# A change to a kernel

A Trainium2 kernel in raw Bass. Each change is traced through the code before it is run; then its result is given, and at the end why.

## The inputs

From the reference program:

~~~python
kernel_name = 'mk_seq_postln_d2_jaxref_r8_ea76f7'
~~~

The reference program's inputs, by name, type and shape:

~~~text
L0_attn_inputs: float32 [4, 512, 128]
L0_attn_ln_gamma: float32 [128]
L0_attn_ln_beta: float32 [128]
L0_attn_Wq: float32 [16, 16]
L0_attn_bq: float32 [16]
L0_attn_Wk: float32 [16, 16]
L0_attn_bk: float32 [16]
L0_attn_Wv: float32 [16, 16]
L0_attn_bv: float32 [16]
L0_attn_Wp: float32 [16, 16]
L0_attn_u_bias: float32 [8, 16]
L0_attn_v_bias: float32 [8, 16]
L0_attn_Wo: float32 [128, 128]
L0_attn_bo: float32 [128]
L0_ffn_rms_w: float32 [128]
L0_ffn_gate_w: float32 [8, 128]
L0_ffn_W1: float32 [8, 128, 512]
L0_ffn_b1: float32 [8, 512]
L0_ffn_W2: float32 [8, 512, 128]
L0_ffn_b2: float32 [8, 128]
L1_attn_W_in: float32 [128, 512]
L1_attn_b_in: float32 [512]
L1_attn_conv_w: float32 [256, 1, 3]
L1_attn_conv_b: float32 [256]
L1_attn_Wa: float32 [256, 256]
L1_attn_ba: float32 [256]
L1_attn_Wb: float32 [256, 256]
L1_attn_bb: float32 [256]
L1_attn_Wc: float32 [256, 256]
L1_attn_bc: float32 [256]
L1_attn_Wo: float32 [256, 128]
L1_attn_bo: float32 [128]
L1_attn_gamma: float32 [128]
L1_attn_beta: float32 [128]
L1_ffn_router_w: float32 [128, 14]
L1_ffn_w1: float32 [14, 128, 256]
L1_ffn_b1: float32 [14, 256]
L1_ffn_w2: float32 [14, 256, 128]
L1_ffn_b2: float32 [14, 128]
~~~

## The kernel

This version passes the check below. Parts that the changes do not touch are left out, as marked.

~~~python
from contextlib import ExitStack
import numpy as np
import concourse.bass as bass
from concourse import mybir
from concourse.alu_op_type import AluOpType as ALU
F32 = mybir.dt.float32
I32 = mybir.dt.int32
U32 = mybir.dt.uint32
ACT = mybir.ActivationFunctionType
AX = mybir.AxisListType
P = 128
B, S, D = 4, 512, 128
TB = S // P
NTOK = B * TB
H, DH = 8, 16
HG = 4
NG = H // HG
SCALE = float(D) ** -0.5
E0, F0 = 8, 512
E1, F1 = 14, 256
INNER = 256
NC = INNER // P
RING = 3
HP = 32
STEPS = B * NG * 2 * TB
def slot_tiles(experts):
    most = (B * S + experts * (P - 1)) // P
    return -(-most // RING) * RING
# ... lines 29 to 31 left out
def columns(fields):
    at, out = 0, {}
    for name, width in fields:
        out[name] = (at, width)
        at += width
    return out, at
FIELDS_A = [("ident", P), ("tri", P), ("wq", P), ("wk0", P), ("wk1", P), ("wv", 2 * D), ("m1_0", P), ("m2_0", P),
            ("m1_1", P), ("m2_1", P), ("wp", P), ("pem", H), ("gamma", 1), ("beta", 1), ("bq", 1), ("v", 1),
            ("pmask", 2), ("bk0", 1), ("bk1", 1), ("u0", 1), ("u1", 1), ("v0", 1), ("v1", 1), ("bv", 2 * D), ("bo", D),
            ("wo0", D), ("wo1", D)]
FIELDS_T = [("cos0", S), ("cos1", S), ("sin0", S), ("sin1", S), ("ka0", S), ("ka1", S), ("kb0", S), ("kb1", S)]
FIELDS_E = [("upper", P), ("ones", P), ("rms", D), ("gate", E0),
            ("rev0", NTOK * E0), ("run0", NTOK * E0), ("thr0", NTOK * E0), ("slot0", NT0 * E0)]
FIELDS_R = [("bo1", D), ("gamma1", 1), ("beta1", 1), ("win", 2 * INNER), ("bin", 2 * NC), ("cw", NC * 3), ("cb", NC),
            ("wa", NC * INNER), ("wb", NC * INNER), ("wc", NC * INNER), ("ba", NC), ("bb", NC), ("bc", NC),
            ("wo1", NC * D), ("router", E1),
            ("rev1", NTOK * E1), ("run1", NTOK * E1), ("thr1", NTOK * E1), ("slot1", NT1 * E1)]
FIELDS_B = FIELDS_E + FIELDS_R
COL_A, WIDE_A = columns(FIELDS_A)
COL_T, WIDE_T = columns(FIELDS_T)
COL_B, WIDE_B = columns(FIELDS_E)
COL_R, WIDE_R = columns(FIELDS_R)
def plan_attention():
    jobs, plan = [], []
    def put(event):
        if event[0] == "job":
            jobs.append(event[1:])
            plan.append(("job", len(jobs) - 1))
        else:
            plan.append(event)
    per = NG * 2 * TB
    later = {}
    def at(step, *events):
        later.setdefault(step, []).extend(events)
    for e in (("kd", 0), ("stats", 0), ("job", "pem", 0), ("job", "wqT", 0), ("job", "fold", 0), ("normz", 0), ("job", "bias", 0), ("job", "zT", 0),
              ("job", "k", 0, 0), ("kb", 0, 0), ("job", "t1", 0, 0), ("job", "t2", 0, 0), ("q", 0, 0), ("job", "corr", 0)):
        put(e)
    for i in range(TB):
        put(("delta", 0, i))
    at(0, ("job", "v", 0), ("job", "k", 0, 1), ("kb", 0, 1))
    at(1, ("job", "t1", 0, 1))
    at(2, ("job", "t2", 0, 1), ("q", 0, 1))
    for b in range(1, B):
        base = per * (b - 1)
        at(base, ("stats", b))
        at(base + 1, ("normz", b))
        at(base + 3, ("job", "zT", b))
        at(base + 4, ("job", "k", b, 0), ("kb", b, 0))
        at(base + 5, ("job", "k", b, 1), ("kb", b, 1))
        at(base + 6, ("job", "v", b))
        at(base + 7, ("job", "t1", b, 0))
        at(base + 8, ("job", "t2", b, 0), ("q", b, 0))
        at(base + 9, ("job", "corr", b))
        at(base + 10, ("job", "t1", b, 1))
        at(base + 11, ("job", "t2", b, 1), ("q", b, 1))
    for m in range(1, B * NG):
        for i in range(TB):
            at(8 * m + i - 5, ("delta", m, i))
    for b in range(B):
        base = per * b
        at(base + 11, ("ctx", 2 * b))
        at(base + 12, ("job", "ctxT", 2 * b))
        at(base + 19, ("ctx", 2 * b + 1))
        at(base + 20, ("job", "ctxT", 2 * b + 1))
        at(base + 21, ("job", "cxT", b))
        at(base + 22, ("job", "out", b))
        at(base + 23, ("post", b))
        at(base + 24, ("post2", b))
        at(base + 25, ("rms", b))
        at(base + 26, ("job", "xT", b))
        at(base + 28, ("job", "logits", b))
    plan += [("score", 0), ("exp", 0, 0), ("exp", 0, 1), ("score", 1)]
    for s in range(STEPS + 2 * per):
        if s < STEPS:
            plan.append(("turn", s, 0))
        if s + 1 < STEPS:
            plan.append(("exp", s + 1, 0))
        if TB <= s < STEPS + TB:
            plan.append(("values", s // TB - 1, s % TB))
        if s + 2 < STEPS:
            plan.append(("score", s + 2))
        if s < STEPS:
            plan.append(("turn", s, 1))
        if s + 1 < STEPS:
            plan.append(("exp", s + 1, 1))
        for e in later.pop(s, []):
            put(e)
    assert not later, later
    return jobs, plan
def plan_after_experts(l, steps_of=lambda b: [("normed", b)]):
    plan = [("gather", 0), ("gather", 1), ("sum", 0)]
    for b in range(1, B + 1):
        if b + 1 < B:
            plan.append(("gather", b + 1))
        if b < B:
            plan.append(("sum", b))
        plan += steps_of(b - 1)
    return plan
def plan_recurrence():
    head = {0: [("normed", 0)], 1: [("z", 0), ("in", 0), ("normed", 1)],
            2: [("conv", 0), ("normed", 2)], 3: [("normed", 3)]}
    plan = plan_after_experts(0, lambda b: head[b])
    for b in range(B + 1):
        if b + 1 < B:
            plan += [("z", b + 1), ("in", b + 1)]
        if b < B:
            plan += [("u", b)]
        if b >= 1:
            plan += [("out", b - 1)]
        if b < B:
            plan += [("gate", b)]
        if b + 1 < B:
            plan += [("conv", b + 1)]
        if b >= 1:
            plan += [("x3", b - 1), ("router", b - 1)]
# ... lines 147 to 151 left out
def build(nc, x_in, ca_in, ct_in, cb_in, wp0_in, wp1_in, out):
    jobs, plan = plan_attention()
    number = {j: k for k, j in enumerate(jobs)}
    power = {e: k + 1 for k, e in enumerate(e for e in plan if e[0] in ("stats", "post", "rms"))}
# ... lines 156 to 162 left out
    xs = [nc.dram_tensor(f"slots_in_{l}", (n * P, D), F32, kind="Internal").ap() for l, n in ((0, NT0), (1, NT1))]
    ys = [nc.dram_tensor(f"slots_out_{l}", (n * P, D), F32, kind="Internal").ap() for l, n in ((0, NT0), (1, NT1))]
    x_view = x_in.rearrange("b (t p) d -> p (b t) d", p=P)
    out_view = out.rearrange("b (t p) d -> p (b t) d", p=P)
    with ExitStack() as ctx:
        def sb(name, shape, dt=F32):
            return ctx.enter_context(nc.sbuf_tensor(name, shape, dt))
        def sem(name):
            return ctx.enter_context(nc.semaphore(name))
        banks = ctx.enter_context(nc.psum_tensor("banks", [P, 8, 512], F32))
# ... lines 173 to 175 left out
        def A(name, rows=slice(None)):
            at, w = COL_A[name]
            return ca[rows, at:at + w]
        def C(name, a=0, n=None, rows=slice(None)):
            at, w = COL_B[name]
            return cb[rows, at + a:at + a + (w - a if n is None else n)]
        QW = S + 1
        WW = max(WW0, WW1)
        ATT1 = WIDE_T + 6 * NG * S + 2 * NG * QW
        arena1 = sb("arena1", [P, max(ATT1, E1 * WW1 + RING * WW)])
        ct = arena1[:, 0:WIDE_T]
        at = WIDE_T
        def by_batch(width):
            nonlocal at
            v = arena1[:, at:at + 2 * NG * width].rearrange("p (r g q) -> p r g q", r=2, g=NG)
            at += 2 * NG * width
            return v
        ka, kb, qb, qa = by_batch(S), by_batch(S), by_batch(S), by_batch(QW)
        wp1 = arena1[:, 0:E1 * WW1]
        wbuf = arena1[:, E1 * WW1:E1 * WW1 + RING * WW].rearrange("p (r w) -> p r w", r=RING)
        def T(name):
            at, w = COL_T[name]
            return ct[:, at:at + w]
        PJ = S + 2
        REC = NC * (2 * PJ + 5 * S * 2 + 2 * S)
# ... lines 201 to 207 left out
        def R(name, a=0, n=None, rows=slice(None)):
            at, w = COL_R[name]
            return cr2[rows, at + a:at + a + (w - a if n is None else n)]
        xa = sb("xa", [P, NTOK, D])
        xb = sb("xb", [P, NTOK, D])
        xc = sb("xc", [P, NTOK, D])
# ... lines 214 to 222 left out
        corr = sb("corr", [P, 2, TB, H])
        t1 = sb("t1", [P, S])
        t2 = sb("t2", [P, S])
# ... lines 226 to 235 left out
        wqT = t3[:, 0:P]
# ... lines 237 to 241 left out
        mv = sb("mv", [P, 2, TB, 2])
        rstd = sb("rstd", [P, 3, TB])
# ... lines 244 to 262 left out
        def rec(*dims):
            n = int(np.prod(dims))
            v = arena2[:, rec_at[0]:rec_at[0] + n]
            rec_at[0] += n
            names = "abc"[:len(dims)]
            return v.rearrange(f"p ({' '.join(names)}) -> p {' '.join(names)}", **{k: d for k, d in zip(names, dims)})
# ... lines 269 to 277 left out
        s_x = [sem(f"s_xin{k}") for k in range(2)]
        s_ca = sem("s_ca")
        s_ct = sem("s_ct")
        s_cb = sem("s_cb")
# ... lines 282 to 284 left out
        s_z = sem("s_z")
        s_x1 = sem("s_x1")
        s_xn2 = sem("s_xn2")
        s_xbo = sem("s_xbo")
        s_set = sem("s_set")
        s_pow = sem("s_pow")
# ... lines 291 to 301 left out
        s_job = sem("s_job")
        s_outd = sem("s_outd")
# ... lines 304 to 349 left out
        DA, PT, CTX, JOB = bank[4], bank[5], bank[6], bank[7]
        NPAIR = STEPS // TB
        def pair_of(p):
            b, g, hp = p // (2 * NG), p // 2 % NG, p % 2
            return b, g, 2 * hp
# ... lines 355 to 363 left out
        def after(name, *where):
            return done[number[(name, *where)]]
        block = ctx.enter_context(nc.Block())
        @block.sync
        def _(eng):
            eng.dma_start(xa[:, 0:TB, :], x_view[:, 0:TB, :]).then_inc(s_x[0], 16)
            eng.dma_start(ca[:, :], ca_in[:, :]).then_inc(s_ca, 16)
            eng.dma_start(ct, ct_in[:, :]).then_inc(s_ct, 16)
            eng.dma_start(xa[:, TB:, :], x_view[:, TB:, :]).then_inc(s_x[1], 16)
            eng.dma_start(cb[:, :], cb_in[:, 0:WIDE_B]).then_inc(s_cb, 16)
            eng.dma_start(wp0, wp0_in[:, :]).then_inc(s_w0, 16)
            eng.wait_ge(s_set, 3)
# ... lines 376 to 380 left out
                def load(m, r):
                    eng.wait_ge(s_xT[l], m - RING + 1)
                    eng.dma_start(xt[:, r, :], xs[l][bass.ds(m * P, P), :]).then_inc(s_xload[l][r], 16)
                def store(m, r):
                    eng.wait_ge(s_yb[l], m + 1)
                    eng.dma_start(ys[l][bass.ds(m * P, P), :], yb[:, r, :]).then_inc(s_ystore[l][r], 16)
# ... lines 387 to 400 left out
            eng.dma_start(cr2, cb_in[:, WIDE_B:WIDE_B + WIDE_R]).then_inc(s_cr, 16)
            eng.wait_ge(*after("logits", B - 1))
            eng.dma_start(wp1, wp1_in[:, :]).then_inc(s_w1, 16)
            expert_rows(0, NT0)
            expert_rows(1, NT1)
            for b in range(B):
                eng.wait_ge(s_fin, TB * (b + 1))
                eng.dma_start(out_view[:, b * TB:(b + 1) * TB, :], xc[:, b * TB:(b + 1) * TB, :]).then_inc(s_store, 16)
            eng.wait_ge(s_store, 16 * B)
        @block.gpsimd
        def _(eng):
            eng.memset(half[:, :], -0.5).then_inc(s_set, 1)
            eng.memset(zeros[:, :], 0.0).then_inc(s_set, 1)
            eng.memset(xnT[:, S:QW], 0.0).then_inc(s_set, 1)
            eng.memset(qa[:, :, :, S:QW], 0.0).then_inc(s_set, 1)
            eng.memset(vv[:, :, :, :], 0.0).then_inc(s_vset, 1)
            eng.wait_ge(s_vset, 1)
            eng.memset(vv.rearrange("p r t (h d) -> p (r t h) d", h=H)[:, :, DH:DH + 1], 1.0).then_inc(s_vset, 1)
            eng.wait_ge(s_set, 4)
            steps = [0]
            def rsqrt(var, dst, width, scale, eps, need):
                eng.wait_ge(*need)
                if steps[0]:
                    eng.wait_ge(s_gstep, steps[0])
                eng.tensor_scalar(dst, var, scale, eps, ALU.mult, ALU.add).then_inc(s_gstep, 1)
                steps[0] += 1
                eng.wait_ge(s_gstep, steps[0])
                eng.tensor_tensor(dst, dst, half[:, 0:width], ALU.pow).then_inc(s_pow, 1)
            for e in plan:
                kind, b = e[0], e[1]
                if kind == "stats":
                    rsqrt(mv[:, 0, :, 1], rstd[:, 0, :], TB, 1.0, 1e-5, (s_var, variance[e]))
                elif kind == "kd":
                    eng.wait_ge(s_ct, 16)
                    for g in range(NG):
                        eng.tensor_tensor(T(f"kb{g}"), T(f"kb{g}"), T(f"ka{g}"), ALU.subtract).then_inc(s_kd, 1)
                elif kind == "normz":
                    if b:
                        eng.wait_ge(s_job, number[("zT", b - 1)] + 1)
                    eng.wait_ge(s_pow, power[("stats", b)])
                    for t in range(TB):
                        eng.tensor_scalar(z[:, t, :], xa[:, b * TB + t, :], mv[:, 0, t, 0:1], rstd[:, 0, t:t + 1],
                                          ALU.subtract, ALU.mult).then_inc(s_z, 1)
                    eng.wait_ge(s_ca, 16)
                    if b == 1:
                        eng.wait_ge(s_x[1], 16)
                    eng.tensor_tensor(xb[:, b * TB:(b + 1) * TB, :], xa[:, b * TB:(b + 1) * TB, :],
                                      A("bo").unsqueeze(1).broadcast_to([P, TB, D]), ALU.add).then_inc(s_xbo, 1)
                elif kind == "kb":
                    g = e[2]
                    eng.wait_ge(*after("k", b, g))
                    if b >= 2:
                        eng.wait_ge(s_score, (b - 1) * NG * 2 * TB)
                    eng.wait_ge(s_kd, NG)
                    eng.tensor_tensor(kb[:, b % 2, g, :], ka[:, b % 2, g, :], T(f"kb{g}"), ALU.add).then_inc(s_kb, 1)
                elif kind == "q" and b:
                    g, r = e[2], b % 2
                    n = NG * (b - 1) + g
                    eng.wait_ge(*after("t2", b, g))
                    if b >= 2:
                        eng.wait_ge(s_score, (b - 1) * NG * 2 * TB)
                    eng.tensor_tensor(qa[:, r, g, 0:S], t1[:, :], t2[:, :], ALU.add).then_inc(s_qs, 1)
                    eng.wait_ge(s_qs, 3 * n + 1)
                    eng.tensor_scalar(t3[:, :], qa[:, r, g, 1:QW], A("pmask")[:, 0:1], None, ALU.mult).then_inc(s_qs, 1)
                    eng.tensor_scalar(qb[:, r, g, :], qa[:, r, g, 0:S], A("pmask")[:, 1:2], None, ALU.mult)\
                       .then_inc(s_qs, 1)
                    eng.wait_ge(s_qs, 3 * n + 3)
                    eng.tensor_tensor(qb[:, r, g, :], qb[:, r, g, :], t3[:, :], ALU.add).then_inc(s_q, 1)
                elif kind == "delta":
                    m, i = e[1], e[2]
                    b, g = divmod(m, NG)
                    eng.wait_ge(*after("corr", b))
                    if m:
                        eng.wait_ge(s_fixed, 8 * (m - 1) + TB + i + 1)
                    eng.tensor_tensor(delta[:, i, :, :], A("ident").unsqueeze(1).broadcast_to([P, HG, P]),
                                      corr[:, b % 2, i, g * HG:(g + 1) * HG].unsqueeze(2).broadcast_to([P, HG, P]),
                                      ALU.mult).then_inc(s_delta, 1)
                elif kind == "post":
                    rsqrt(mv[:, 1, :, 1], rstd[:, 1, :], TB, 1.0, 1e-5, (s_var, variance[e]))
                elif kind == "post2":
                    eng.wait_ge(s_pow, power[("post", b)])
                    for t in range(TB):
                        eng.tensor_scalar(xb[:, b * TB + t, :], xb[:, b * TB + t, :], mv[:, 1, t, 0:1],
                                          rstd[:, 1, t:t + 1], ALU.subtract, ALU.mult).then_inc(s_x1, 1)
                elif kind == "rms":
                    rsqrt(ssq[:, b * TB:(b + 1) * TB], rstd[:, 2, :], TB, 1.0 / D, 1e-6, (s_sq, TB * (b + 1)))
            nvar = len(variance)
            def move(l, rows_from, ready):
                eng.wait_ge(s_zs, 16 * ((NT0 + NT1) // 3))
                eng.wait_ge(*ready)
                for t in range(NTOK):
                    eng.indirect_dma_start(xs[l][:, :], bass.IndirectOffsetOnAxis(ap=pos[:, t:t + 1], axis=0),
                                           rows_from[:, t, :], None).then_inc(s_disp[l], 16)
                for r in range(RING):
                    eng.wait_ge(s_ystore[l][r], 16 * ((NT0, NT1)[l] // RING))
            def gather(l, b):
                for t in range(b * TB, (b + 1) * TB):
                    eng.indirect_dma_start(xa[:, t, :], None, ys[l][:, :],
                                           bass.IndirectOffsetOnAxis(ap=pos[:, t:t + 1], axis=0))\
                       .then_inc(s_gath[l][b], 16)
            def deviations(l, kind, b, k):
                tiles = slice(b * TB, (b + 1) * TB)
                rsqrt(mva[:, k, tiles, 1], rstda[:, k, tiles], TB, 1.0, 1e-5, (s_var, nvar + place_of[(l, kind, b)]))
            move(0, xc, (s_rt, 4))
            for kind, b in middle:
# ... lines 506 to 512 left out
                elif kind == "u":
                    for c in range(NC):
                        eng.wait_ge(s_uf, NC * b + c + 1)
                        eng.wait_ge(s_rsg, NC * b + c + 1)
                        eng.tensor_tensor(uu[:, r, c, :], uu[:, r, c, :], sg[:, r, c, :], ALU.mult).then_inc(s_u, 1)
                elif kind == "gate":
                    for c in range(NC):
                        eng.wait_ge(s_ract, 3 * (NC * b + c) + 2)
                        eng.tensor_tensor(gb[:, r, c, :], gb[:, r, c, :], uu[:, r, c, :], ALU.mult).then_inc(s_bu, 1)
                elif kind == "scan":
                    for c in range(NC):
                        eng.wait_ge(s_scan, NC * b + c + 1)
                        eng.wait_ge(s_ract, 3 * (NC * b + c) + 3)
                        eng.tensor_tensor(ga[:, r, c, :], ga[:, r, c, :], gc[:, r, c, :], ALU.mult).then_inc(s_cy, 1)
                        eng.wait_ge(s_cy, 2 * (NC * b + c) + 1)
                        eng.tensor_tensor(ga[:, r, c, :], ga[:, r, c, :], uu[:, r, c, :], ALU.add).then_inc(s_cy, 1)
# ... lines 529 to 535 left out
        def _(eng):
            for kind, *w in plan:
                if kind == "exp":
# ... lines 539 to 541 left out
                    if s >= 2:
                        eng.wait_ge(s_pT, 2 * (s - 2) + jj + 1)
                    eng.activation(prob[:, r, :], bank[r], ACT.Exp, bias=nmax[:, s % 2, jj:jj + 1]).then_inc(s_exp, 1)
                elif kind == "turn":
                    s, jj = w
# ... lines 547 to 552 left out
                elif kind == "ctx":
                    m = w[0]
                    eng.wait_ge(s_pv, 2 * TB * (m + 1))
                    if m:
                        eng.wait_ge(s_job, number[("ctxT", m - 1)] + 1)
                    eng.activation(cxr, CTX, ACT.Copy).then_inc(s_cx, 1)
                elif kind == "job" and jobs[w[0]][0] in by_act:
                    k = w[0]
                    name, b = jobs[k]
                    eng.wait_ge(s_job, k + 1)
                    if name == "wqT":
                        eng.activation(wqT, job_bank[k][:, 0:P], ACT.Copy).then_inc(s_outa, 1)
                    elif name == "fold":
                        eng.activation(wo[:, :], bank[4][:, P:2 * P], ACT.Copy).then_inc(s_wo, 1)
                        eng.activation(wt[:, :], job_bank[k], ACT.Copy).then_inc(s_outa, 1)
                    elif name == "zT":
                        if b:
                            eng.wait_ge(s_job, number[("t2", b - 1, NG - 1)] + 1)
                        eng.activation(xnT[:, 0:S], job_bank[k], ACT.Identity, bias=A("beta"), scale=A("gamma"))\
                           .then_inc(s_outa, 1)
                    else:
                        if b:
                            eng.wait_ge(s_job, number[("out", b - 1)] + 1)
                        eng.activation(cxT, job_bank[k], ACT.Copy).then_inc(s_outa, 1)
                elif kind == "rms":
# ... lines 578 to 584 left out
            def router_exp(l, E, need):
                eng.wait_ge(s_rt, need)
                eng.activation(rt[1][:, 0:NTOK * E], rt[0][:, 0:NTOK * E], ACT.Exp).then_inc(s_rte, 1)
            def experts(l, nt, F, func):
                CH = F // P
                def tile(m, r, first):
                    eng.wait_ge(s_h[l], m + 1)
                    if not first:
                        eng.wait_ge(s_y[l], m - (RING - 1))
                    for c in range(CH):
                        eng.activation(hT[:, r, c * P:(c + 1) * P], bank[r][:, c * P:(c + 1) * P], func,
                                       bias=wbuf[:, r, 2 * F + c:2 * F + c + 1]).then_inc(s_act[l], 1)
                for m in range(2 * RING):
                    tile(m, m % RING, m < RING)
# ... lines 599 to 603 left out
            for kind, b in middle:
# ... lines 605 to 619 left out
                elif kind == "conv":
                    for c in range(NC):
                        eng.wait_ge(s_conv, NC * b + c + 1)
                        if b >= 1:
                            eng.wait_ge(s_uf, NC * (b - 1) + c + 1)
                        eng.activation(sc[:, c, :], cv[:, c, :], ACT.Sigmoid, bias=R("cb", c, 1)).then_inc(s_rs, 1)
                elif kind == "gate":
                    for c in range(NC):
                        for q, (dst, f, bias) in enumerate(((ga, ACT.Sigmoid, "ba"), (gb, ACT.Sigmoid, "bb"),
# ... lines 629 to 637 left out
                            eng.activation(dst[:, r, c, :], bank[4 + (3 * (NC * b + c) + q) % 2][:, :], f,
                                           bias=R(bias, c, 1)).then_inc(s_ract, 1)
            router_exp(1, E1, 5)
            experts(1, NT1, F1, ACT.Gelu)
        @block.tensor
        def _(eng):
# ... lines 644 to 646 left out
            for kind, *w in plan:
# ... lines 648 to 663 left out
                    def diagonal(jj):
                        rows = slice(HP * (j0 + jj), HP * (j0 + jj + 1))
                        return eng.matmul(DA[:, jj * P:(jj + 1) * P], qa[rows, r, g, mine], ka[rows, r, g, mine],
                                          start=True, stop=True)
                    def before(jj):
                        rows = slice(HP * (j0 + jj), HP * (j0 + jj + 1))
                        if i:
                            eng.matmul(bank[2 * (s % 2) + jj][:, 0:split], qa[rows, r, g, mine], ka[rows, r, g, 0:split],
                                       start=True, stop=True)
                    def behind(jj):
                        rows = slice(HP * (j0 + jj), HP * (j0 + jj + 1))
                        eng.matmul(bank[2 * (s % 2) + jj][:, split:S], qb[rows, r, g, mine], kb[rows, r, g, split:S],
                                   start=True, stop=True)
# ... lines 677 to 705 left out
                elif kind == "job":
# ... lines 707 to 722 left out
                    elif name == "fold":
                        eng.wait_ge(*after("wqT", 0))
                        for n, m in enumerate(("m1_0", "m2_0", "m1_1", "m2_1")):
                            mm = eng.matmul(bk[:, n * P:(n + 1) * P], wqT, A(m), start=True, stop=True)
                    elif name == "bias":
                        eng.wait_ge(*after("pem", 0))
                        eng.wait_ge(s_v, 5)
                        for n, m in enumerate(("m1_0", "m2_0", "m1_1", "m2_1")):
# ... lines 731 to 733 left out
                    elif name == "zT":
                        eng.wait_ge(s_z, TB * (a[0] + 1))
                        for t in range(TB):
                            mm = eng.transpose(bk[:, t * P:(t + 1) * P], z[:, t, :], ident)
                    elif name == "k":
                        eng.wait_ge(*after("zT", a[0]))
                        mm = eng.matmul(bk, A(f"wk{a[1]}"), xnT[:, 0:S], start=True, stop=True)
                    elif name == "v":
                        eng.wait_ge(*after("zT", a[0]))
                        for t in range(TB):
                            mm = eng.matmul(bk[:, t * D:(t + 1) * D], xnT[:, t * P:(t + 1) * P],
                                            A("wv").rearrange("p (h d) -> p h d", h=H)[:, :, 0:DH],
                                            start=True, stop=True)
                    elif name in ("t1", "t2"):
                        b, g = a
                        eng.wait_ge(*after("zT", b))
                        eng.wait_ge(*after("fold", 0))
                        n = 2 * g + (name == "t2")
                        mm = eng.matmul(bk, wt[:, n * P:(n + 1) * P], xnT[:, 0:S], start=True, stop=True)
                    elif name == "corr":
                        eng.wait_ge(*after("zT", a[0]))
                        eng.wait_ge(*after("bias", 0))
                        eng.wait_ge(s_set, 4)
                        for t in range(TB):
# ... lines 758 to 773 left out
                    elif name == "xT":
                        eng.wait_ge(s_xn2, TB * (a[0] + 1))
                        for t in range(TB):
                            mm = eng.transpose(bk[:, t * P:(t + 1) * P], xc[:, a[0] * TB + t, :], ident)
                    elif name == "logits":
                        eng.wait_ge(*after("xT", a[0]))
                        eng.wait_ge(s_cb, 16)
                        for t in range(TB):
                            mm = eng.matmul(bk[:, t * E0:(t + 1) * E0], xnT2[:, t * P:(t + 1) * P], C("gate"),
                                            start=True, stop=True)
                    mm.then_inc(s_job, 1)
            def counts(l, E):
                eng.wait_ge(s_rt, 4 * l + 2)
                eng.matmul(bank[0][:, 0:NTOK * E], C("upper"), rt[2][:, 0:NTOK * E], start=True, stop=True)\
                   .then_inc(s_rtp, 1)
                eng.matmul(bank[1][:, 0:NTOK * E], C("ones"), rt[2][:, 0:NTOK * E], start=True, stop=True)\
                   .then_inc(s_rtp, 1)
            def experts(l, nt, F):
                CH = F // P
                def transpose(m, r, it):
                    eng.wait_ge(s_xload[l][r], (it + 1) * 16)
                    if not (isinstance(m, int) and m == 0):
                        eng.wait_ge(s_xTs[l], m)
                    eng.transpose(bank[6][:, 0:P], xt[:, r, :], ident).then_inc(s_xT[l], 1)
                def hidden(m, r, first):
                    eng.wait_ge(s_xTs[l], m + 1)
                    eng.wait_ge(s_wb[l], m + 1)
                    if not first:
                        eng.wait_ge(s_act[l], (m - (RING - 1)) * CH)
                    for c in range(CH):
                        mm = eng.matmul(bank[r][:, c * P:(c + 1) * P], wbuf[:, r, c * P:(c + 1) * P], xTs[:, r, :],
                                        start=True, stop=True)
                    mm.then_inc(s_h[l], 1)
                def result(m, r, first):
                    eng.wait_ge(s_act[l], (m + 1) * CH)
                    if not first:
                        eng.wait_ge(s_yb[l], m - (RING - 1))
                    for c in range(CH):
                        mm = eng.matmul(bank[3 + r][:, 0:D], hT[:, r, c * P:(c + 1) * P],
                                        wbuf[:, r, F + c * D:F + (c + 1) * D], start=(c == 0), stop=(c == CH - 1))
                    mm.then_inc(s_y[l], 1)
# ... lines 815 to 883 left out
        def _(eng):
            last = [None]
            tally = {}
            def count(s):
                tally[s.name] = tally.get(s.name, 0) + 1
                last[0] = (s, tally[s.name])
                return s
            def own():
                eng.wait_ge(*last[0])
# ... lines 893 to 896 left out
            for g in range(NG):
                eng.tensor_tensor(col[:, 4 + 2 * g:5 + 2 * g], A(f"u{g}"), A(f"v{g}"), ALU.subtract).then_inc(count(s_v), 1)
            own()
            eng.tensor_copy(colB, col[:, 0:1].broadcast_to([P, P])).then_inc(count(s_v), 1)
            eng.tensor_copy(sel.rearrange("p (j d) -> p j d", j=HG),
                            A("ident").rearrange("p (j d) -> p j d", j=HG)[:, :, 0:DH]).then_inc(count(s_v), 1)
            def stats(rows, half_, sem_out):
                own()
                for t in range(TB):
                    eng.bn_stats(st[:, t, :], rows(t)).then_inc(count(s_v), 1)
                own()
                for t in range(TB):
                    eng.bn_aggr(mv[:, half_, t, :], st[:, t, :]).then_inc(count(sem_out if t == TB - 1 else s_v), 1)
            for kind, *w in plan:
                if kind == "stats":
                    b = w[0]
                    if b < 2:
                        eng.wait_ge(s_x[b], 16)
                    stats(lambda t: xa[:, b * TB + t, :], 0, s_var)
                elif kind == "score":
                    s = w[0]
                    p, i = divmod(s, TB)
                    b, g, j0 = pair_of(p)
                    pair = banks[:, 2 * (s % 2):2 * (s % 2) + 2, :]
                    eng.wait_ge(s_score, s + 1)
                    eng.copy_predicated(pair[:, :, i * P:(i + 1) * P],
                                        A("tri").bitcast(U32).unsqueeze(1).broadcast_to([P, 2, P]),
                                        DA[:, 0:2 * P].rearrange("p (j k) -> p j k", j=2)).then_inc(count(s_diag), 1)
                    wide = min(P, S - 1 - i * P)
                    beside_ = pair[:, :, i * P + 1:i * P + 1 + wide]
                    own()
                    if j0 == 0:
                        eng.wait_ge(s_delta, TB * (NG * b + g) + i + 1)
                    eng.tensor_tensor(beside_, beside_, delta[:, i, j0:j0 + 2, 0:wide], ALU.add).then_inc(count(s_v), 1)
                    own()
                    if s >= 2:
                        eng.wait_ge(s_exp, 2 * (s - 2) + 2)
                    eng.tensor_reduce(nmax[:, s % 2, :], pair, AX.X, ALU.max, negate=True).then_inc(count(s_fixed), 1)
                elif kind == "q" and w[0] == 0:
                    g = w[1]
                    own()
                    eng.tensor_tensor(qa[:, 0, g, 0:S], t1[:, :], t2[:, :], ALU.add).then_inc(count(s_v), 1)
                    own()
                    eng.wait_ge(s_set, 4)
                    eng.tensor_scalar(t3[:, :], qa[:, 0, g, 1:QW], A("pmask")[:, 0:1], None, ALU.mult)\
                       .then_inc(count(s_v), 1)
                    own()
                    eng.scalar_tensor_tensor(out=qb[:, 0, g, :], in0=qa[:, 0, g, 0:S], scalar=A("pmask")[:, 1:2],
                                             in1=t3[:, :], op0=ALU.mult, op1=ALU.add).then_inc(count(s_q0), 1)
                elif kind == "post":
                    b = w[0]
                    stats(lambda t: xb[:, b * TB + t, :], 1, s_var)
                elif kind == "job" and jobs[w[0]][0] not in by_act:
                    k = w[0]
                    name, *a = jobs[k]
                    bk = job_bank[k]
                    if name == "xT":
                        b = a[0]
                        eng.wait_ge(s_cb, 16)
                        eng.wait_ge(s_pow, power[("rms", b)])
                        for t in range(TB):
                            eng.scalar_tensor_tensor(out=xc[:, b * TB + t, :], in0=xb[:, b * TB + t, :],
                                                     scalar=rstd[:, 2, t:t + 1], in1=C("rms"),
                                                     op0=ALU.mult, op1=ALU.mult).then_inc(count(s_xn2), 1)
                    own()
                    eng.wait_ge(s_job, k + 1)
                    if name == "pem":
                        eng.tensor_copy(pm1[:, :], bk[:, 0:H]).then_inc(count(s_outd), 1)
                    elif name == "bias":
                        eng.tensor_tensor(few[:, 0:4], bk[:, 0:4], col[:, 4:8], ALU.add).then_inc(count(s_v), 1)
                        eng.tensor_copy(few[:, 4:4 + 2 * H], bk[:, 4:4 + 2 * H]).then_inc(count(s_outd), 1)
                    elif name == "k":
                        b, g = a
                        eng.wait_ge(s_ct, 16)
                        if b >= 2:
                            eng.wait_ge(s_score, (b - 1) * NG * 2 * TB)
                            eng.wait_ge(s_kb, NG * (b - 1))
                        eng.scalar_tensor_tensor(out=ka[:, b % 2, g, :], in0=bk, scalar=A(f"bk{g}"),
                                                 in1=T(f"ka{g}"), op0=ALU.add, op1=ALU.add).then_inc(count(s_outd), 1)
                    elif name == "v":
                        if a[0] >= 2:
                            eng.wait_ge(s_pv, (a[0] - 1) * 2 * NG * TB)
                        eng.wait_ge(s_vset, 2)
                        for t in range(TB):
                            eng.tensor_tensor(vv[:, a[0] % 2, t, :].rearrange("p (h d) -> p h d", h=H)[:, :, 0:DH],
                                              bk[:, t * D:(t + 1) * D].rearrange("p (h d) -> p h d", h=H),
                                              A("bv").rearrange("p (h d) -> p h d", h=H)[:, :, 0:DH], ALU.add)\
                               .then_inc(count(s_outd if t == TB - 1 else s_v), 1)
                    elif name == "t1":
                        b, g = a
                        n = NG * b + g
                        if n > NG:
                            eng.wait_ge(s_q, n - NG)
                        eng.scalar_tensor_tensor(out=t1[:, :], in0=bk, scalar=few[:, 2 * g:2 * g + 1],
                                                 in1=T(f"cos{g}"), op0=ALU.add, op1=ALU.mult).then_inc(count(s_outd), 1)
                    elif name == "t2":
                        b, g = a
                        n = NG * b + g
                        if n > NG:
                            eng.wait_ge(s_q, n - NG)
                        eng.scalar_tensor_tensor(out=t2[:, :], in0=bk, scalar=few[:, 2 * g + 1:2 * g + 2],
                                                 in1=T(f"sin{g}"), op0=ALU.add, op1=ALU.mult).then_inc(count(s_outd), 1)
                    elif name == "corr":
                        b = a[0]
                        if b >= 2:
                            eng.wait_ge(s_delta, TB * NG * (b - 1))
                        eng.tensor_tensor(corr[:, b % 2, :, :], bk[:, 0:TB * H].rearrange("p (t h) -> p t h", t=TB),
                                          few[:, 4 + H:4 + 2 * H].unsqueeze(1).broadcast_to([P, TB, H]), ALU.add)\
                           .then_inc(count(s_outd), 1)
                    elif name == "ctxT":
                        b, g = divmod(a[0], NG)
                        rows = bk.rearrange("p (t j d) -> p t j d", t=TB, j=HG)
                        eng.reciprocal(rinv[:, :, :], rows[:, :, :, DH]).then_inc(count(s_v), 1)
                        own()
                        if b and g == 0:
                            eng.wait_ge(s_job, number[("cxT", b - 1)] + 1)
                        eng.tensor_tensor(cxq[:, :, g * HG * DH:(g + 1) * HG * DH].rearrange("p t (j d) -> p t j d", j=HG),
                                          rows[:, :, :, 0:DH], rinv[:, :, :].unsqueeze(3).broadcast_to([P, TB, HG, DH]),
                                          ALU.mult).then_inc(count(s_outd), 1)
                    elif name == "out":
                        b = a[0]
                        eng.wait_ge(s_xbo, b + 1)
                        eng.tensor_tensor(xb[:, b * TB:(b + 1) * TB, :], bk.rearrange("p (t d) -> p t d", t=TB),
                                          xb[:, b * TB:(b + 1) * TB, :], ALU.add).then_inc(count(s_outd), 1)
                    elif name == "xT":
                        if a[0]:
                            eng.wait_ge(s_job, number[("logits", a[0] - 1)] + 1)
                        eng.tensor_copy(xnT2[:, :], bk).then_inc(count(s_outd), 1)
                    elif name == "logits":
# ... lines 1026 to 1028 left out
            def route(l, E, nt, width, logits):
                N = NTOK * E
                K = (C, R)[l]
                def ie(v):
                    return v[:, 0:N].rearrange("p (i e) -> p i e", e=E)
                def ei(v):
                    return v[:, 0:N].rearrange("p (e i) -> p i e", e=E)
                def over_e(v):
                    return v.unsqueeze(2).broadcast_to([P, NTOK, E])
# ... lines 1038 to 1040 left out
                own()
                eng.tensor_reduce(top, ie(logits), AX.X, ALU.max).then_inc(count(s_v), 1)
                own()
                eng.tensor_tensor(ie(rt[0]), ie(logits), over_e(top), ALU.subtract).then_inc(count(s_rt), 1)
                own()
                eng.scalar_tensor_tensor(out=rt[3][:, 0:N], in0=rt[0][:, 0:N], scalar=0.0, in1=K(f"rev{l}"),
                                         op0=ALU.is_ge, op1=ALU.mult).then_inc(count(s_v), 1)
                own()
                eng.tensor_reduce(best, ie(rt[3]), AX.X, ALU.max).then_inc(count(s_v), 1)
# ... lines 1050 to 1062 left out
                own()
                eng.tensor_tensor(rt[4][:, 0:N], rt[4][:, 0:N], bank[1][:, 0:N], ALU.subtract).then_inc(count(s_v), 1)
                counts = rt[3][:, 0:N].rearrange("p (e i) -> p e i", e=E)[:, :, NTOK - 1:NTOK]
                eng.tensor_tensor(rt[1][:, 0:N].rearrange("p (e i) -> p e i", e=E),
# ... lines 1067 to 1071 left out
                own()
                eng.tensor_tensor_scan(upto, C("ones", 0, E), ntile, 0.0, ALU.mult, ALU.add).then_inc(count(s_v), 1)
                own()
                ends = rt[1][0:1, 0:E * NTOK]
                M = nt * E
# ... lines 1077 to 1084 left out
                eng.tensor_scalar(offs[:, 0:nt], tex[:, 0:nt], float(E - 1), float(width), ALU.min, ALU.mult)\
                   .then_inc(count(s_rt), 1)
                eng.tensor_tensor(ntile, upto, ntile, ALU.subtract).then_inc(count(s_v), 1)
                own()
                eng.scalar_tensor_tensor(out=rt[3][:, 0:N].rearrange("p (e i) -> p e i", e=E),
                                         in0=ntile.unsqueeze(2).broadcast_to([P, E, NTOK]), scalar=float(P),
                                         in1=rt[4][:, 0:N].rearrange("p (e i) -> p e i", e=E),
                                         op0=ALU.mult, op1=ALU.add).then_inc(count(s_v), 1)
                own()
                eng.tensor_tensor(rt[4][:, 0:N], rt[3][:, 0:N], rt[2][:, 0:N], ALU.mult).then_inc(count(s_v), 1)
                own()
                eng.tensor_reduce(place, ei(rt[4]), AX.X, ALU.add).then_inc(count(s_v), 1)
# ... lines 1097 to 1099 left out
            def experts(l, nt, F, width, wp):
                def fetch(m, r, first):
                    off = eng.value_load(offs[0:1, bass.ds(m, 1)], min_val=0, max_val=((E0, E1)[l] - 1) * width)
                    if not first:
                        eng.wait_ge(s_y[l], m - (RING - 1))
                        eng.wait_ge(s_yb[l], m - (RING - 1))
                    eng.tensor_copy(wbuf[:, r, 0:width], wp[:, bass.ds(off, width)]).then_inc(s_wb[l], 1)
                def turned(m, r, first):
                    eng.wait_ge(s_xT[l], m + 1)
                    if not first:
                        eng.wait_ge(s_h[l], m - (RING - 1))
                    eng.tensor_copy(xTs[:, r, :], bank[6][:, 0:P]).then_inc(s_xTs[l], 1)
                def result(m, r, turn, first):
                    eng.wait_ge(s_y[l], m + 1)
                    if not first:
                        eng.wait_ge(s_ystore[l][r], turn * 16)
                    eng.wait_ge(s_wb[l], m + 1)
                    eng.tensor_tensor(yb[:, r, :], bank[3 + r][:, 0:D], wbuf[:, r, 2 * F + F // P:width], ALU.add)\
                       .then_inc(s_yb[l], 1)
# ... lines 1119 to 1132 left out
            def stats_of(rows, k, tiles):
                own()
                for t in tiles:
                    eng.bn_stats(sta[:, t, :], rows[:, t, :]).then_inc(count(s_v), 1)
                own()
                for t in tiles:
                    eng.bn_aggr(mva[:, k, t, :], sta[:, t, :]).then_inc(count(s_var if t == tiles[-1] else s_v), 1)
            def normed_of(dst, rows, k, tiles, sem_each):
                own()
                for t in tiles:
                    eng.tensor_scalar(dst(t), rows[:, t, :], mva[:, k, t, 0:1], rstda[:, k, t:t + 1],
                                      ALU.subtract, ALU.mult).then_inc(count(sem_each), 1)
            def returned(l, b, tiles):
                eng.wait_ge(s_gath[l][b], 16 * TB)
                own()
                for t in tiles:
                    eng.scalar_tensor_tensor(out=xc[:, t, :], in0=xa[:, t, :], scalar=sm[:, 4, t:t + 1],
                                             in1=xb[:, t, :], op0=ALU.mult, op1=ALU.add).then_inc(count(s_v), 1)
                stats_of(xc, 0, tiles)
            npow = len(power)
# ... lines 1153 to 1158 left out
            for kind, b in middle:
# ... lines 1160 to 1163 left out
                elif kind == "normed":
                    eng.wait_ge(s_pow, npow + place_of[(0, "sum", b)])
                    normed_of(lambda t: xc[:, t, :], xc, 0, tiles, s_v)
                    stats_of(xc, 1, tiles)
                elif kind == "z":
                    eng.wait_ge(s_pow, npow + place_of[(0, "normed", b)])
                    if b:
                        eng.wait_ge(s_turn, turn[("in", b - 1)])
# ... lines 1172 to 1179 left out
                elif kind == "conv":
                    for c in range(NC):
# ... lines 1182 to 1187 left out
                        for k in (1, 2):
                            own()
                            eng.scalar_tensor_tensor(out=cv[:, c, :], in0=pj[:, r, c, k:k + S],
                                                     scalar=R("cw", 3 * c + k, 1), in1=cv[:, c, :],
                                                     op0=ALU.mult, op1=ALU.add)\
                               .then_inc(count(s_conv if k == 2 else s_v), 1)
                elif kind == "u":
                    for c in range(NC):
# ... lines 1196 to 1238 left out
def kernel(**inputs):
# ... lines 1240 to 1246 left out
    def diagonal(w, transposed=False):
        m = np.zeros((P, P), f32)
        for h in range(H):
            m[h * DH:(h + 1) * DH, h * DH:(h + 1) * DH] = w.T if transposed else w
        return m
    def column(v):
        return np.reshape(v, (-1, 1))
    def across(v):
        return np.broadcast_to(np.reshape(v, (1, -1)), (P, v.size))
    fa = {"ident": eye, "tri": np.tril(np.ones((P, P), f32)), "wq": diagonal(a["L0_attn_Wq"]),
          "wp": diagonal(a["L0_attn_Wp"]),
          "gamma": column(a["L0_attn_ln_gamma"]), "beta": column(a["L0_attn_ln_beta"]),
          "bq": column(np.tile(a["L0_attn_bq"], H)), "v": column(a["L0_attn_v_bias"]),
# ... lines 1260 to 1268 left out
    pem, pmask = np.zeros((P, H), f32), np.zeros((P, 2), f32)
# ... lines 1270 to 1276 left out
        cos, sin, ka, kb = np.full((P, S), SCALE, f32), np.zeros((P, S), f32), np.zeros((P, S), f32), np.zeros((P, S), f32)
# ... lines 1278 to 1301 left out
    def chunks(w, n):
        return w.reshape(n, P, -1).transpose(1, 0, 2).reshape(P, -1)
# ... lines 1304 to 1311 left out
    for l, (E, nt) in enumerate(((E0, NT0), (E1, NT1))):
        fb[f"rev{l}"] = across(np.tile(np.arange(E, 0, -1), NTOK))
        fb[f"run{l}"] = across(np.tile(np.arange(NTOK) > 0, E))
        fb[f"thr{l}"] = across(np.tile(P * np.arange(NTOK), E))
        fb[f"slot{l}"] = across(np.repeat(np.arange(nt), E))
    def packed(fields, values):
        return np.concatenate([np.asarray(values[n], f32).reshape(P, w) for n, w in fields], axis=1)
    def experts(w1, b1, w2, b2):
        E, _, F = w1.shape
        return np.concatenate([w1.transpose(1, 0, 2), w2.reshape(E, F // P, P, D).transpose(2, 0, 1, 3).reshape(P, E, -1),
                               b1.reshape(E, F // P, P).transpose(2, 0, 1), np.broadcast_to(b2[None], (P, E, D))],
                              axis=2).reshape(P, -1)
# ... lines 1324 to 1328 left out
    args = [nc.dram_tensor(n + "_in", v.shape, F32, kind="ExternalInput").ap() for n, v in arrays.items()]
    args.append(nc.dram_tensor("out", (B, S, D), F32, kind="ExternalOutput").ap())
# ... lines 1331 to 1334 left out
~~~

## The check

Each version is built for the chip and then run in the instruction-level simulator with its race detector on. The run must end, and the outputs must be finite and agree with the reference within bounds. A version can fail by a data race, a semaphore race, a deadlock, NaN or inf, wrong values, a read of memory that it has not written, or a refusal by the build. The simulator fills memory that was never written with NaN and refuses most reads of bytes that still belong to an earlier tile.

## Change 1, to the kernel above

~~~diff
--- before.py
+++ after.py
@@ -63,59 +63,60 @@
     later = {}
     def at(step, *events):
         later.setdefault(step, []).extend(events)
-    for e in (("kd", 0), ("stats", 0), ("job", "pem", 0), ("job", "wqT", 0), ("job", "fold", 0), ("normz", 0), ("job", "bias", 0), ("job", "zT", 0),
-              ("job", "k", 0, 0), ("kb", 0, 0), ("job", "t1", 0, 0), ("job", "t2", 0, 0), ("q", 0, 0), ("job", "corr", 0)):
+    for e in (("stats", 0), ("normz", 0), ("kd", 0), ("job", "pem", 0), ("job", "wqT", 0), ("job", "fold", 0),
+              ("job", "bias", 0), ("job", "zT", 0), ("job", "t1", 0, 0), ("job", "t2", 0, 0), ("job", "k", 0, 0),
+              ("kb", 0, 0), ("q", 0, 0), ("job", "corr", 0)):
         put(e)
     for i in range(TB):
         put(("delta", 0, i))
-    at(0, ("job", "v", 0), ("job", "k", 0, 1), ("kb", 0, 1))
-    at(1, ("job", "t1", 0, 1))
-    at(2, ("job", "t2", 0, 1), ("q", 0, 1))
+    at(0, ("job", "v", 0))
+    at(1, ("job", "k", 0, 1), ("kb", 0, 1))
+    at(2, ("job", "t1", 0, 1))
+    at(3, ("job", "t2", 0, 1), ("q", 0, 1), ("xbo", 0))
     for b in range(1, B):
         base = per * (b - 1)
-        at(base, ("stats", b))
-        at(base + 1, ("normz", b))
-        at(base + 3, ("job", "zT", b))
-        at(base + 4, ("job", "k", b, 0), ("kb", b, 0))
-        at(base + 5, ("job", "k", b, 1), ("kb", b, 1))
-        at(base + 6, ("job", "v", b))
+        first = 3 if b == 1 else 0
+        at(base if b == 1 else base - 1, ("stats", b))
+        at(base + first, ("normz", b))
+        at(base + first + 1, ("job", "zT", b))
+        at(base + first + 2, ("job", "k", b, 0), ("kb", b, 0))
+        at(base + first + 3, ("job", "k", b, 1), ("kb", b, 1))
         at(base + 7, ("job", "t1", b, 0))
         at(base + 8, ("job", "t2", b, 0), ("q", b, 0))
         at(base + 9, ("job", "corr", b))
         at(base + 10, ("job", "t1", b, 1))
         at(base + 11, ("job", "t2", b, 1), ("q", b, 1))
+        at(base + 13, ("job", "v", b), ("xbo", b))
     for m in range(1, B * NG):
         for i in range(TB):
             at(8 * m + i - 5, ("delta", m, i))
     for b in range(B):
         base = per * b
-        at(base + 11, ("ctx", 2 * b))
         at(base + 12, ("job", "ctxT", 2 * b))
-        at(base + 19, ("ctx", 2 * b + 1))
         at(base + 20, ("job", "ctxT", 2 * b + 1))
         at(base + 21, ("job", "cxT", b))
-        at(base + 22, ("job", "out", b))
-        at(base + 23, ("post", b))
-        at(base + 24, ("post2", b))
+        at(base + 22, ("job", "out", b), ("post", b))
+        at(base + 23, ("post2", b))
         at(base + 25, ("rms", b))
-        at(base + 26, ("job", "xT", b))
-        at(base + 28, ("job", "logits", b))
+        at(base + 28, ("xn2", b))
+        at(base + 30, ("job", "xT", b))
+        at(base + 31, ("job", "logits", b))
     plan += [("score", 0), ("exp", 0, 0), ("exp", 0, 1), ("score", 1)]
     for s in range(STEPS + 2 * per):
         if s < STEPS:
             plan.append(("turn", s, 0))
-        if s + 1 < STEPS:
-            plan.append(("exp", s + 1, 0))
         if TB <= s < STEPS + TB:
             plan.append(("values", s // TB - 1, s % TB))
-        if s + 2 < STEPS:
-            plan.append(("score", s + 2))
+            if (s // TB - 1) % 2 == 1 and s % TB == TB - 1:
+                plan.append(("ctx", (s // TB - 1) // 2))
         if s < STEPS:
             plan.append(("turn", s, 1))
         if s + 1 < STEPS:
-            plan.append(("exp", s + 1, 1))
+            plan += [("exp", s + 1, 0), ("exp", s + 1, 1)]
         for e in later.pop(s, []):
             put(e)
+        if s + 2 < STEPS:
+            plan.append(("score", s + 2))
     assert not later, later
     return jobs, plan
 def plan_after_experts(l, steps_of=lambda b: [("normed", b)]):
@@ -434,14 +435,16 @@
                     eng.wait_ge(s_ct, 16)
                     for g in range(NG):
                         eng.tensor_tensor(T(f"kb{g}"), T(f"kb{g}"), T(f"ka{g}"), ALU.subtract).then_inc(s_kd, 1)
-                elif kind == "normz":
-                    if b:
-                        eng.wait_ge(s_job, number[("zT", b - 1)] + 1)
+                elif kind == "normz" and b:
+                    eng.wait_ge(s_job, number[("zT", b - 1)] + 1)
                     eng.wait_ge(s_pow, power[("stats", b)])
                     for t in range(TB):
                         eng.tensor_scalar(z[:, t, :], xa[:, b * TB + t, :], mv[:, 0, t, 0:1], rstd[:, 0, t:t + 1],
                                           ALU.subtract, ALU.mult).then_inc(s_z, 1)
+                elif kind == "xbo":
                     eng.wait_ge(s_ca, 16)
+                    if b == 0:
+                        eng.wait_ge(s_x[0], 16)
                     if b == 1:
                         eng.wait_ge(s_x[1], 16)
                     eng.tensor_tensor(xb[:, b * TB:(b + 1) * TB, :], xa[:, b * TB:(b + 1) * TB, :],
@@ -932,6 +935,11 @@
                     if s >= 2:
                         eng.wait_ge(s_exp, 2 * (s - 2) + 2)
                     eng.tensor_reduce(nmax[:, s % 2, :], pair, AX.X, ALU.max, negate=True).then_inc(count(s_fixed), 1)
+                elif kind == "normz" and w[0] == 0:
+                    eng.wait_ge(s_pow, power[("stats", 0)])
+                    for t in range(TB):
+                        eng.tensor_scalar(z[:, t, :], xa[:, t, :], mv[:, 0, t, 0:1], rstd[:, 0, t:t + 1],
+                                          ALU.subtract, ALU.mult).then_inc(s_z, 1)
                 elif kind == "q" and w[0] == 0:
                     g = w[1]
                     own()
@@ -943,6 +951,14 @@
                     own()
                     eng.scalar_tensor_tensor(out=qb[:, 0, g, :], in0=qa[:, 0, g, 0:S], scalar=A("pmask")[:, 1:2],
                                              in1=t3[:, :], op0=ALU.mult, op1=ALU.add).then_inc(count(s_q0), 1)
+                elif kind == "xn2":
+                    b = w[0]
+                    eng.wait_ge(s_cb, 16)
+                    eng.wait_ge(s_pow, power[("rms", b)])
+                    for t in range(TB):
+                        eng.scalar_tensor_tensor(out=xc[:, b * TB + t, :], in0=xb[:, b * TB + t, :],
+                                                 scalar=rstd[:, 2, t:t + 1], in1=C("rms"),
+                                                 op0=ALU.mult, op1=ALU.mult).then_inc(count(s_xn2), 1)
                 elif kind == "post":
                     b = w[0]
                     stats(lambda t: xb[:, b * TB + t, :], 1, s_var)
@@ -950,14 +966,6 @@
                     k = w[0]
                     name, *a = jobs[k]
                     bk = job_bank[k]
-                    if name == "xT":
-                        b = a[0]
-                        eng.wait_ge(s_cb, 16)
-                        eng.wait_ge(s_pow, power[("rms", b)])
-                        for t in range(TB):
-                            eng.scalar_tensor_tensor(out=xc[:, b * TB + t, :], in0=xb[:, b * TB + t, :],
-                                                     scalar=rstd[:, 2, t:t + 1], in1=C("rms"),
-                                                     op0=ALU.mult, op1=ALU.mult).then_inc(count(s_xn2), 1)
                     own()
                     eng.wait_ge(s_job, k + 1)
                     if name == "pem":
~~~

### Trace

1. The hunks in order.
- Prelude of `plan_attention`: `("normz", 0)` goes before `("kd", 0)`. Jobs t1, t2 of (0,0) go before k (0,0).
- Steps 0 to 3: v at 0, k(0,1) and kb at 1, t1 at 2, t2, q and new `xbo` at 3.
- Batches b>=1: stats, normz, zT and k move. v goes to base+13 with `("xbo", b)`.
- Tail: `ctx` leaves `later`, post and post2 move up one, new `xn2` at base+28, xT at +30, logits at +31.
- Main loop: `exp(s+1, 0)` follows `turn(s, 1)`, `ctx` follows the last `values` of a group, `score(s+2)` goes last.
- GpSimd: normz only for b>=1, with `xbo` split off (`xb`, `s_xbo`, `s_x`, `s_ca`).
- Vector: normz 0 (`z`, `mv`, `rstd`, `s_z`), `xn2` (`xc`, `s_xn2`), and the block removed from xT.

2. Constants: NG=2, per=16, STEPS=64, TB=4. Last `later` key is 48+31=79, below 96, so `assert not later` holds. The last v/xbo key is 32+13=45.

3. Do `power` and the variance order still agree with execution? The order is stats0, stats1 (step 0), stats2 (15), post0 (22), rms0 (25), stats3 (31), post1 (38), rms1 (41), and so on. `power` is computed from `plan`, and GpSimd walks the same plan. The relative order is unchanged.

4. Vector normz 0. `eng.wait_ge(s_pow, power[("stats", 0)])` is 1, met by the GpSimd `pow` instruction. That rsqrt waited on `s_var`, raised by Vector's last `bn_aggr`. So `rstd[:, 0, :]`, `mv` and `xa` (through `s_x[0]` in stats 0) are written first. GpSimd reaches stats 0 right after its memsets, with nothing that needs Vector's later work: no cycle. The operands are SBUF tensors with [P,1] scalars, legal for Vector.

5. Can `s_z`, now raised by two engines, be met by the wrong increments? Vector raises it 4 times. TensorE zT 0 waits for 4. GpSimd normz 1 first runs `eng.wait_ge(s_job, number[("zT", b - 1)] + 1)`, so its increments 5 to 8 follow zT 0. That line closes the semaphore race and also the rewrite of `z`.

6. Can GpSimd stats 1 overwrite `rstd[:, 0, :]` while Vector normz 0 reads it? GpSimd waits on `s_var` of stats 1. Before stats 1 Vector waited `s_job` for t1(0,0), which follows zT 0, which waited on all four `s_z`. Closed. Vector's own rewrite of `mv[:, 0]` in stats 1 is covered likewise. For stats 2 at step 15, GpSimd normz 1 (step 3) has read `mv`; Vector has by then waited `s_job` for k(1,0) at step 5, behind zT 1 with `s_z` 8. For stats 3 at 31, normz 2 is at 16 and k(2,0) at 18. Closed.

7. The removed GpSimd wait on `s_ca`. It now comes at step 3, after `delta (0, i)` reads `A("ident")`. Delta waits `*after("corr", 0)`. Vector read `A("u0")` and `A("ident")` before the plan, and TensorE read `A("wk0")` for k before corr, so the copy-in of `ca` has landed earlier in that chain. The line that waits inside Vector is left out, but its reads are unchanged and precede the plan.

8. `xbo`. b=0 waits `s_x[0]`, b=1 waits `s_x[1]`, and b=2, 3 follow on the same engine. normz 1 now runs ten steps before xbo 1; its `xa` tiles are covered because its `s_pow` follows stats 1, where Vector waited `s_x[1]`. xbo b is at 16b-3 and out b at 16b+22, guarded by `eng.wait_ge(s_xbo, b + 1)`. xbo 0 is at 3 against out 0 at 22. The count runs 1, 2, 3, 4.

9. Prelude order. t1(0,0) reads `few`, written by bias on Vector; `own()` waits bias's `s_outd`. The first `few` write raises only `s_v`, but precedes that instruction on Vector, whose queue the Trainium skill states as strict FIFO; the DRAIN warning about same-engine reads is answered by the semaphore wait on the later instruction. q(0,0) then runs `own()` against k(0,0)'s `s_outd`, a later count than t1's and t2's. `t3` shares bytes with `wqT`; fold precedes t1 in `s_job`. Closed.

10. v(b) now comes after t2(b,1), yet act's zT guards `xnT` with `number[("t2", b - 1, NG - 1)] + 1`. Can zT(b+1) overwrite `xnT` while v(b) still reads? Batch 1: t2(1,1) is at step 11, v(1) at 13, zT(2) at 17. Act also runs `eng.wait_ge(s_job, k + 1)` with zT 2's own k. `s_job` is raised in job order by matmuls, which the Trainium skill says complete in program order, so v(1) is finished. The weaker wait is redundant. Batch 0: v at 0, zT 1 at 4.

11. `vv` timing. values of batch b start at 16b+4, v(b) lies at 16b-3. Vector's `s_pv` wait for b=2 is 16, met by values of pair 3, i=3, at step 19; v(2) is at 29. No cycle. For b=3 the wait is 32, met at 35, and v is at 45.

12. k(b) moved earlier. For b=2 it is at 18, with `s_score` needing 16: score 15 is placed at step 13. `s_kb` needs 2: kb(0,1) is at step 1. For b=3, k at 34 needs 32 scores, score 31 being at 29. Closed. q(0,1) at step 3 precedes score 8 at step 6, which first needs it.

13. `ctx`. It fires for s=8m+11: m=0 at 11, m=1 at 19, m=7 at 67. The wait `2 * TB * (m + 1)` counts exactly the values events up to there. On act it stands between turn(s,0) and turn(s,1). values at s=11 needs pair 1, steps 4 to 7, all turned earlier. ctxT follows at 12, 20 and so on. No cycle from the printed lines; the inner waits of values are left out.

14. exp and score. exp(s+1) needs score(s+1), placed at the end of step s-1, and `s_pT` of step s-1. Vector's reduce for score(s+2) needs `s_exp` 2s+2, from step s-1. delta(m,i) at 8m+i-5 needs `s_fixed` of score 8m+i-4, placed at 8m+i-6, and feeds score 8m+i at 8m+i-2. corr 1 at 9 precedes delta(2,0) at 11. Every dependency points backwards in the plan.

15. xn2. rms b at +25, xn2 at +28, xT at +30. `rstd[:, 2]` is rewritten by rms b+1 at +41; its `s_sq` chain goes through out and post of b+1, issued on Vector after xn2, and xT's `own()` path has waited on later work. `xb` comes from post2 through act's rms and `s_pow`. TensorE xT waits `s_xn2` TB*(b+1), now raised by an earlier event. `xnT2` rewrite for b waits logits b-1, at +15. logits 3 at 79 still gates the load of `wp1`.

16. Left out: `job_bank`, `done`, the bank-reuse wait in TensorE's job, and score's and values' waits. The prelude keeps nine jobs in a permuted order. Nothing printed shows a dependence that breaks.

17. Weighing. No fault is found. The riskiest new access is Vector's write of `z` and increments of `s_z` beside GpSimd's, closed by `eng.wait_ge(s_job, number[("zT", b - 1)] + 1)`; next is v's late read of `xnT`, closed by `eng.wait_ge(s_job, k + 1)`. The forecast is a pass, with residual risk in the unseen bank assignment.

Verdict before the run: it passes the check (chance of passing: 83 in 100).

### Result

The version failed with a data race.

~~~text
RaceCondition: Single-core race (core 0)
READ(arena1) without proper synchronization with prior op WRITE(arena1) that updates s_ct to 16, but this READ only waited on s_ct >= 0. The prior op is SDMA packets on HWDGE queue of SP (qSPDynamicHW) engines 0,1,2,3,4,5,6,7,8,9,10,11,12,13,14,15 (#2 on engine 0).
Prior Instruction I-54 :  SP DMACopy out=[dt.float32@arena1_set:[[12456, 128], [1, 4096]]] in=[dt.float32@ct_in_set:[[4096, 128], [1, 4096]]] queue=qSPDynamicHW mode=Copy oob_is_err=True cce_op=AluOpType.bypass single_packet=False ant_dge_precooked=True  update:S[s_ct]+=16
Current Instruction I-4479 : DVE TensorScalarPtr wait:S[s_job]>=6 out=[dt.float32@t1_set:[[512, 128], [1, 512]]] in=[dt.float32@banks_set+1536:[[4096, 128], [1, 512]], dt.float32@few_set:[[20, 128], [1, 1]], dt.float32@arena1_set:[[12456, 128], [1, 512]]] op0=AluOpType.add reverse0=False op1=AluOpType.mult reverse1=False apply_transpose=False is_tensor_scalar_addr=False is_scalar_tensor_tensor=True is_tensor_tensor_scan=False negate_second_output=False  update:S[s_outd]++1
~~~

## Trying a fix

The message names Vector's I-4479, which reads 512 columns of `arena1` with only s_ct >= 0 behind it, while I-54, the `ct` load, raises s_ct to 16. The operands `t1`, `few` and a multiply identify job t1(0,0) reading `T("cos0")`. Its s_job>=6 is k + 1: pem, wqT, fold, bias and zT are jobs 0 to 4, so t1 is 5. Before the change k(0,0) preceded it, and that branch's `eng.wait_ge(s_ct, 16)` covered the later t1 and t2. The change put both ahead of k. GpSimd's own wait in `kd` does not order this chain. The repair must make Vector wait before its first table read. Placing the wait in the t1 branch keeps the new order; t2 reads `T("sin0")` later on Vector, so the same wait covers it.

~~~diff
--- before.py
+++ after.py
@@ -993,4 +993,5 @@
                     elif name == "t1":
                         b, g = a
+                        eng.wait_ge(s_ct, 16)
                         n = NG * b + g
                         if n > NG:
~~~

Vector now waits for the full 16 of `s_ct` before reading `cos0`, and t2 and k follow it. The load is issued by SP without a wait on Vector, so no cycle arises, and no count changes. The early `A("ident")` read in delta is likely covered through corr. The remaining risk is a second fault that this early race hid, chiefly in the left-out bank assignment and bank-reuse waits after so many events moved. Chance of passing: 77 in 100.

The patched version passed the check.

The pass confirms that the added wait closes the race at job t1(0,0) and that no further fault shows in this check; the patched version was not run on a chip. The patch cures the fault and keeps the change's order, giving up only a start of t1 before the `ct` load has landed. The try's "The repair must make Vector wait" is too strict: an order that reaches t1 through another engine's wait for the full `s_ct`, as the one through `kd` did before the change, would also do. The forecast's "likely covered through corr" rests partly on left-out lines.

## Why change 1 failed

The rule is that a read of DMA-written bytes needs proof that the DMA is complete somewhere in the order before it, such as a wait for its full completion count. The Trainium skill says that only the full 16 means all data landed.

Before the change two waits gave t1(0,0) that order. One was in Vector's k(0,0). The other was GpSimd's `eng.wait_ge(s_ct, 16)` in `kd`, which ran ahead of GpSimd's own stats 0 and normz 0, and zT and so t1 follow those. Either wait alone was enough. The change moved t1 ahead of the first, and it took away the second by placing `("kd", 0)` behind stats 0 and giving normz 0 to Vector.

On a chip, the same missing order stands: t1 could read table bytes that have not arrived and give wrong queries. How often is not run.

The trace in hindsight. Step 9 went wrong. It examined `few`, `t3` and q's `own()` for the moved t1, then wrote "Closed" without taking up the operand `in1=T(f"cos{g}")` or asking who fills `ct`. Searching the printed Vector code for `s_ct` finds one wait, in `k`; step 1 had even listed the swap that puts t1 and t2 ahead of it. Step 7 did this search for `s_ca` but not for `s_ct`.

Step 1 also listed the move of `("kd", 0)`, and no later step asked what its `s_ct` wait had covered.

Step 16's "Nothing printed shows a dependence that breaks" is therefore false, and step 17 inherits it. Step 16's count of nine jobs is right. Step 12's opening "k(b) moved earlier" holds only for batches 2 and 3: k(0,0) went behind t1 and t2, k(0,1) went from step 0 to 1, and batch 1's two k jobs each went one step later.

To carry over. When jobs on one engine are reordered, list every operand of the job that moves forward and find the wait that covers each; a DMA wait sitting in the job it overtook no longer protects it, and a wait on another engine protects it only while a chain of semaphores still leads from that wait to the job.
